# A change to a kernel

A Trainium2 kernel in raw Bass. Each change is traced through the code before it is run; then its result is given, and at the end why.

## The inputs

The reference program's inputs, by name, type and shape:

~~~text
L0_attn_x: float32 [2, 2048, 256]
L0_attn_Wq: float32 [256, 256]
L0_attn_bq: float32 [256]
L0_attn_Wk: float32 [256, 256]
L0_attn_bk: float32 [256]
L0_attn_Wv: float32 [256, 256]
L0_attn_bv: float32 [256]
L0_attn_Wo: float32 [256, 256]
L0_attn_bo: float32 [256]
L0_ffn_gamma_x: float32 [256]
L0_ffn_gamma_slot: float32 [256]
L0_ffn_slot_embeds: float32 [8, 128, 256]
L0_ffn_w1: float32 [256, 1024]
L0_ffn_w2: float32 [1024, 256]
L0_c: float32 [2, 256]
L0_wmod: float32 [256, 1536]
L1_attn_ln_gamma: float32 [256]
L1_attn_ln_beta: float32 [256]
L1_attn_W_in: float32 [256, 1160]
L1_attn_b_in: float32 [1160]
L1_attn_A_log: float32 [8]
L1_attn_D_skip: float32 [8]
L1_attn_dt_bias: float32 [8]
L1_attn_W_out: float32 [512, 256]
L1_attn_b_out: float32 [256]
L1_ffn_gate_w: float32 [16, 256]
L1_ffn_Wg: float32 [16, 512, 256]
L1_ffn_Wu: float32 [16, 512, 256]
L1_ffn_Wd: float32 [16, 256, 512]
L1_ffn_Ws_g: float32 [512, 256]
L1_ffn_Ws_u: float32 [512, 256]
L1_ffn_Ws_d: float32 [256, 512]
L1_c: float32 [2, 256]
L1_wmod: float32 [256, 1536]
~~~

## The kernel

This version passes the check below. Parts that the changes do not touch are left out, as marked.

~~~python
import concourse.bass as bass
from concourse import mybir
from contextlib import ExitStack
F32 = mybir.dt.float32
BF16 = mybir.dt.bfloat16
I32 = mybir.dt.int32
U32 = mybir.dt.uint32
ALU = mybir.AluOpType
FR = mybir.dt.float32r
ACT = mybir.ActivationFunctionType
AX = mybir.AxisListType.X
P = 128
B, T, C = 2, 2048, 256
# ... lines 14 to 16 left out
GT = 4
GW = GT * P
NG = NTB // GT
NMOD = 6
SA, CA, GA, SB, CB, GB = range(NMOD)
# ... lines 22 to 29 left out
    def sb(name, shape, dt=F32):
        return ctx.enter_context(nc.sbuf_tensor(name, shape, dt))
# ... lines 32 to 55 left out
        sb, ps, sem = setup(nc, ctx)
# ... lines 57 to 100 left out
def modulation(nc, m, b, block, ctx, layer):
    sb, ps, sem = setup(nc, ctx)
# ... lines 103 to 107 left out
    names = "rows_ps neg mag sgn sgn2 scaled gated stored".split()
# ... lines 109 to 111 left out
    def _(sp):
        sp.wait_ge(s["gated"], 1)
        sp.wait_ge(s["scaled"], 1)
# ... lines 115 to 136 left out
    def _(dve):
# ... lines 138 to 142 left out
        nc.vector.tensor_scalar_add(scales, scales, 1.0).then_inc(s["scaled"], 1)
# ... lines 144 to 150 left out
        nc.vector.tensor_tensor(gates, mag[:], sgn[:], ALU.mult).then_inc(s["gated"], 1)
# ... lines 152 to 188 left out
    sb, ps, sem = setup(nc, ctx)
# ... lines 190 to 213 left out
def finish_stats(nc, sems, m, n0, n1, eps=LN_EPS):
# ... lines 215 to 218 left out
    def vector():
        dve.tensor_tensor(mean, st[:, :, 1], st[:, :, 4], ALU.add).then_inc(a, 1)
        dve.tensor_tensor(tmp, st[:, :, 1], st[:, :, 4], ALU.subtract).then_inc(a, 1)
# ... lines 222 to 232 left out
def attention_projections(nc, m):
    with ExitStack() as ctx:
        sb, ps, sem = setup(nc, ctx)
# ... lines 236 to 243 left out
        normed, cols_ready, cols_copied, t_ready, t_copied, q_ready, q_copied, k_ready, k_copied, v_ready, v_copied = [
            sem("a_" + n) for n in ("normed", "cols_ready", "cols_copied", "t_ready", "t_copied", "q_ready", "q_copied",
# ... lines 246 to 248 left out
        def _(dve):
            nc.vector.memset(m.v[:, :, C:C + 1], 1.0)
            def normalise(i, b):
                for k in range(GT):
                    t = bass.ds(b * NTB + i * GT + k, 1)
                    nc.vector.tensor_scalar(h[:, b, k, :], m.x[:, t, :].squeeze(1), m.mean[:, t], m.rstd[:, t],
                                            ALU.subtract, ALU.mult).then_inc(normed, 1)
            def group(i, b, last):
                n = i * B + b + 1
                if not last:
                    if not (isinstance(i, int) and i == 0 and b == 0):
                        dve.wait_ge(t_ready, n - 1)
                    normalise(i + b, 1 - b)
                dve.wait_ge(k_ready, n)
                for o in range(CH):
                    ins = nc.vector.tensor_scalar(m.kT[:, o, bass.ds(b * T + i * GW, GW)], pk[:, o, :], m.kb[:, o:o + 1],
                                                  None, ALU.add)
                ins.then_inc(k_copied, 1)
                dve.wait_ge(v_ready, n)
                nc.vector.tensor_tensor(m.v[:, bass.ds(b * NTB + i * GT, GT), 0:C], pv[:], over(m.vrow[:, b], GT),
                                        ALU.add).then_inc(v_copied, 1)
            normalise(0, 0)
            group(0, 0, False)
            group(0, 1, False)
            with dve.Fori(1, NG - 1) as i:
                group(i, 0, False)
                group(i, 1, False)
            group(NG - 1, 0, False)
            group(NG - 1, 1, True)
        @block.scalar
        def _(act):
# ... lines 280 to 282 left out
            def copy_t(i, b):
                act.wait_ge(t_ready, i * B + b + 1)
                for o in range(CH):
                    last = nc.scalar.activation(hT[:, b, o], pT[:, o], ACT.Identity, scale=cols[:, b, CA, o:o + 1],
                                                bias=cols[:, b, SA, o:o + 1])
                last.then_inc(t_copied, 1)
            copy_t(0, 0)
            def group(i, b, last=False):
                act.wait_ge(q_ready, i * B + b + 1)
                for o in range(CH):
                    ins = nc.scalar.activation(m.qT[:, o, bass.ds(b * T + i * GW, GW)], pq[:, o, :], ACT.Identity,
                                               bias=m.qb[:, o:o + 1])
                ins.then_inc(q_copied, 1)
                if not last:
                    copy_t(i + b, 1 - b)
            with act.Fori(0, NG - 1) as i:
                group(i, 0)
                group(i, 1)
            group(NG - 1, 0)
            group(NG - 1, 1, True)
        @block.tensor
        def _(pe):
            def transposes(i, b):
                n = i * B + b + 1
                pe.wait_ge(normed, n * GT)
# ... lines 308 to 311 left out
                last.then_inc(t_ready, 1)
# ... lines 313 to 319 left out
            def group(i, b, last_one=False):
                n = i * B + b + 1
                pe.wait_ge(t_copied, n)
                for dst, wt, free, done in ((pq, m.wq, q_copied, q_ready), (pk, m.wk, k_copied, k_ready)):
                    pe.wait_ge(free, n - 1)
                    for o in range(CH):
                        for k in range(CH):
                            last = nc.tensor.matmul(dst[:, o, :], wt[:, k, o * P:(o + 1) * P], hT[:, b, k, :],
                                                    start=k == 0, stop=k == CH - 1)
                    last.then_inc(done, 1)
                if not last_one:
                    transposes(i + b, 1 - b)
                pe.wait_ge(v_copied, n - 1)
                for j in range(GT):
                    for k in range(CH):
                        last = nc.tensor.matmul(pv[:, j, :], hT[:, b, k, j * P:(j + 1) * P], m.wvo[:, b, k, :],
                                                start=k == 0, stop=k == CH - 1)
                last.then_inc(v_ready, 1)
            with pe.Fori(0, NG - 1) as i:
                group(i, 0)
                group(i, 1)
            group(NG - 1, 0)
            group(NG - 1, 1, True)
def attention(nc, m, w):
    scale = float(C) ** -0.5
    with ExitStack() as ctx:
        sb, ps, sem = setup(nc, ctx)
# ... lines 347 to 354 left out
        q_staged, s_ready, masked, max_done, nmax_done, exp_done, t_ready, t_copied, pv_done, rden_done, x_done = [
            sem("b_" + n) for n in ("q_staged", "s_ready", "masked", "max_done", "nmax_done", "exp_done", "t_ready",
                                    "t_copied", "pv_done", "rden_done", "x_done")]
# ... lines 358 to 364 left out
        first = [max(it - 1, 0) for it in range(NTB)]
        nkeys = [NTB - f for f in first]
        ngroups = [-(-n // GT) for n in nkeys]
        before = [sum(ngroups[:it]) for it in range(NTB + 1)]
# ... lines 369 to 371 left out
        def _(pool):
            with pool.Fori(0, B) as b:
# ... lines 374 to 380 left out
        def _(pe):
            def scores(b, it):
                pe.wait_ge(q_staged, b * NTB + it + 1)
                pe.wait_ge(exp_done, b * NTB + it)
                for g in range(ngroups[it]):
                    w = width(it, g)
                    for k in range(CH):
                        last = nc.tensor.matmul(pS[:, g * GW:g * GW + w], qs[:, it % 2, k, :],
                                                m.kT[:, k, bass.ds(b * T + first[it] * P + g * GW, w)],
                                                start=k == 0, stop=k == CH - 1)
                last.then_inc(s_ready, 1)
            def transposes(b, it, g, n):
# ... lines 393 to 396 left out
                last.then_inc(t_ready, 1)
            def values(b, it, g, n):
                pe.wait_ge(t_copied, b * before[-1] + n + 1)
                for j in range(width(it, g) // P):
                    last = nc.tensor.matmul(pO[:, it % 2, 0:C + 1], pT[:, n % 2, j * P:(j + 1) * P],
                                            m.v[:, bass.ds(b * NTB + first[it] + g * GT + j, 1), :].squeeze(1),
                                            start=g == 0 and j == 0, stop=g * GT + j == nkeys[it] - 1)
                last.then_inc(pv_done, 1)
            with pe.Fori(0, B) as b:
                scores(b, 0)
                for it in range(NTB):
# ... lines 408 to 410 left out
                    pe.wait_ge(x_done, b * NTB + max(it - 1, 0))
# ... lines 412 to 419 left out
        def _(act):
            def exps(b, it):
# ... lines 422 to 426 left out
                nc.scalar.activation(pr[:, it % 2, 0:nkeys[it] * P], pS[:, 0:nkeys[it] * P], ACT.Exp,
                                     bias=nmax[:, it % 2:it % 2 + 1], scale=scale).then_inc(exp_done, 1)
            def copies(b, it):
                for g in range(ngroups[it]):
                    n = before[it] + g
                    act.wait_ge(t_ready, b * before[-1] + n + 1)
# ... lines 433 to 435 left out
            with act.Fori(0, B) as b:
# ... lines 437 to 443 left out
        def _(dve):
            def maxima(b, it):
# ... lines 446 to 451 left out
                nc.vector.tensor_scalar(nmax[:, it % 2:it % 2 + 1], nmax[:, it % 2:it % 2 + 1], -scale, None,
                                        ALU.mult).then_inc(nmax_done, 1)
            def update(b, it):
# ... lines 455 to 459 left out
                nc.vector.scalar_tensor_tensor(out=xt, in0=pO[:, it % 2, 0:C], scalar=r, in1=xt,
                                               op0=ALU.mult, op1=ALU.add).then_inc(x_done, 1)
                dve.wait_ge(x_done, b * NTB + it + 1)
                nc.vector.bn_stats(m.st[:, bass.ds(b * NTB + it, 1), :].squeeze(1), xt)
            with dve.Fori(0, B) as b:
# ... lines 465 to 475 left out
def row_norms(nc, m, ss, clamped, powed, n, value, dve_side):
    if dve_side:
        nc.vector.tensor_scalar(ss, ss, 1e-24, None, ALU.max).then_inc(clamped, 1)
    else:
        nc.gpsimd.wait_ge(clamped, value)
        nc.gpsimd.tensor_tensor(ss, ss, m.neghalf[:, 0:n], ALU.pow).then_inc(powed, 1)
def slot_norms(nc, m, b, block, ctx):
    sb, ps, sem = setup(nc, ctx)
# ... lines 484 to 486 left out
    b.powed, b.gammaed = sem("s_powed"), sem("s_gammaed")
# ... lines 488 to 495 left out
    def _(pool):
        pool.wait_ge(b.half_set, 1)
        row_norms(nc, m, ss[:], clamped, b.powed, E, 1, False)
    @block.vector
    def _(dve):
        dve.wait_ge(squared, E)
        row_norms(nc, m, ss[:], clamped, b.powed, E, 1, True)
        nc.vector.tensor_scalar(b.gamma[:], b.gamma[:], float(C) ** 0.5, None, ALU.mult).then_inc(b.gammaed, 1)
        nc.vector.tensor_scalar(m.gx[:], m.gx[:], float(C) ** 0.5, None, ALU.mult)
def slot_embeddings(nc, m, b, block, ctx):
    sb, ps, sem = setup(nc, ctx)
    pT = ps("s_pT", [P, CH, GW])
    scaled, t_ready, t_copied = sem("s_scaled"), sem("s_t_ready"), sem("s_t_copied")
    @block.vector
    def _(dve):
        dve.wait_ge(b.powed, 1)
        dve.wait_ge(b.gammaed, 1)
        for t in range(E):
            nc.vector.scalar_tensor_tensor(out=b.se[:, t], in0=b.se[:, t], scalar=b.ss[:, t:t + 1], in1=b.gamma[:],
                                           op0=ALU.mult, op1=ALU.mult).then_inc(scaled, 1)
        for a in range(E // GT):
            dve.wait_ge(t_ready, a + 1)
            nc.vector.tensor_copy(m.seT[:, :, a * GW:(a + 1) * GW], pT[:]).then_inc(t_copied, 1)
    @block.tensor
    def _(pe):
        pe.wait_ge(b.shaped, 1)
        for a in range(E // GT):
            pe.wait_ge(scaled, (a + 1) * GT)
# ... lines 524 to 528 left out
            last.then_inc(t_ready, 1)
def soft_mixture(nc, m):
    with ExitStack() as ctx:
        sb, ps, sem = setup(nc, ctx)
# ... lines 533 to 548 left out
        hg = work[:].rearrange("p s (k c) -> p s k c", c=C)[:, :, 0:GT, :]
# ... lines 550 to 552 left out
        names = ("own stat0 stat1 stat2 stat3 stat4 normed scaled shifted squared clamped powed xn_done xT_ready xT_copied "
                 "l_ready max_done nmax_done exp_done raw_done t_ready t_copied_a t_copied_d sl_ready rsum_done sl_scaled "
                 "h_ready h_done y_ready y_done r_ready cmax_done cnmax_done cexp_done pt_ready pt_copied o_ready "
                 "crs_done x_done spread").split()
# ... lines 557 to 577 left out
        def _(pool):
            pool.wait_ge(s["stat2"], 1)
            with pool.Fori(0, B) as b:
                rstd = m.rstd[:, bass.ds(b * NTB, NTB)]
                nc.gpsimd.tensor_tensor(rstd, rstd, m.neghalf[:, 0:NTB], ALU.pow).then_inc(s["stat4"], 1)
                nc.gpsimd.tensor_copy(own, m.mod[:, bass.ds(b, 1), SB:CB + 1, :].squeeze(1)).then_inc(s["own"], 1)
                pool.wait_ge(s["own"], b + 1)
                for g in range(NG):
                    n = b * NG + g + 1
                    hb = hg[:, g % 2]
                    pool.wait_ge(s["scaled"], n)
                    nc.gpsimd.tensor_tensor(hb, hb, over(own[:, 0], GT), ALU.add).then_inc(s["shifted"], 1)
                    row_norms(nc, m, ss[:, g * GT:(g + 1) * GT], s["clamped"], s["powed"], GT, n, False)
        @block.vector
        def _(dve):
            st_vector()
            def normalise(b, g):
                for k in range(GT):
                    t = bass.ds(b * NTB + g * GT + k, 1)
                    nc.vector.tensor_scalar(hg[:, g % 2, k, :], m.x[:, t, :].squeeze(1), m.mean[:, t], m.rstd[:, t],
                                            ALU.subtract, ALU.mult).then_inc(s["normed"], 1)
                dve.wait_ge(s["own"], b + 1)
                dve.wait_ge(s["normed"], (b * NG + g + 1) * GT)
                nc.vector.tensor_tensor(hg[:, g % 2], hg[:, g % 2], over(own[:, 1], GT), ALU.mult).then_inc(s["scaled"], 1)
            def rows(b, g):
                n = b * NG + g + 1
                dve.wait_ge(s["squared"], n * GT)
                row_norms(nc, m, ss[:, g * GT:(g + 1) * GT], s["clamped"], s["powed"], GT, n, True)
                dve.wait_ge(s["powed"], n)
                for k in range(GT):
                    t = g * GT + k
                    nc.vector.scalar_tensor_tensor(out=xn[:, t, :], in0=hg[:, g % 2, k, :], scalar=ss[:, t:t + 1],
# ... lines 610 to 617 left out
            def copy_t(b, key):
                n = at[key]
                dve.wait_ge(s["t_ready"], b * len(seq) + n + 1)
# ... lines 621 to 634 left out
            with dve.Fori(0, B) as b:
                dve.wait_ge(s["o_ready"], b * NTB)
                dve.wait_ge(s["stat4"], b + 1)
# ... lines 638 to 668 left out
                def update(b, t):
# ... lines 670 to 674 left out
                    nc.vector.scalar_tensor_tensor(out=xt, in0=pO[:, t % 2, 0:C], scalar=r, in1=xt,
                                                   op0=ALU.mult, op1=ALU.add).then_inc(s["x_done"], 1)
                    dve.wait_ge(s["x_done"], n)
# ... lines 678 to 691 left out
        def _(act):
            def exps(b, et):
# ... lines 694 to 696 left out
                nc.scalar.activation(work[:, et % 2], pL[:], ACT.Exp, bias=nmax[:, et % 2:et % 2 + 1],
                                     accum_out=esum[:, et % 2:et % 2 + 1]).then_inc(s["exp_done"], 1)
                nc.scalar.copy(raw[:, et, :], pL[:]).then_inc(s["raw_done"], 1)
            def cexps(b, t):
# ... lines 701 to 704 left out
                nc.scalar.activation(pc[:, t % 2], pL[:, t % 2 * NS:(t % 2 + 1) * NS], ACT.Exp,
                                     bias=cmax[:, t % 2:t % 2 + 1], accum_out=csum[:, t % 2:t % 2 + 1]).then_inc(s["cexp_done"], 1)
# ... lines 707 to 709 left out
            with act.Fori(0, B) as b0:
                b = b0
                for g in range(NG):
                    n = b * NG + g + 1
                    act.wait_ge(s["shifted"], n)
                    for k in range(GT):
                        if g or k:
                            act.wait_ge(s["squared"], b * NTB + g * GT + k)
                        nc.scalar.activation(sq, hg[:, g % 2, k, :], ACT.Square,
# ... lines 719 to 725 left out
                for et in range(E):
                    b = fresh(act, b0)
                    for g in range(2):
                        n = at["exp", et, g]
                        act.wait_ge(s["t_ready"], b * len(seq) + n + 1)
# ... lines 731 to 747 left out
        def _(pe):
# ... lines 749 to 758 left out
            def transposes(b, key):
# ... lines 760 to 770 left out
                last.then_inc(s["t_ready"], 1)
# ... lines 772 to 778 left out
            with pe.Fori(0, B) as b0:
                b = b0
                for g in range(NG):
                    pe.wait_ge(s["xn_done"], b * NTB + (g + 1) * GT)
                    if g == 0:
                        pe.wait_ge(s["pt_copied"], b * NTB)
                        pe.wait_ge(s["x_done"], b * NTB)
# ... lines 786 to 801 left out
                    if et + 1 < E:
                        logits(b, et + 1)
                    pe.wait_ge(s["exp_done"], b * E + et + 1)
                    pe.wait_ge(s["sl_scaled"], b * E + max(et - 1, 0))
                    transposes(b, ("exp", et, 0))
                    for g in range(NG):
                        if g + 1 < NG:
                            transposes(b, ("exp", et, g + 1))
                        slots(b, et, g)
                    if et:
                        pe.wait_ge(s["sl_scaled"], b * E + et)
                        transposes(b, ("slots", et - 1, 0))
                pe.wait_ge(s["sl_scaled"], b * E + E)
                transposes(b, ("slots", E - 1, 0))
                b = fresh(pe, b0)
                await_copy(pe, b, len(seq) - 1)
                pe.wait_ge(s["raw_done"], b * E + E)
                for a in range(SH):
                    for j in range(HT):
                        n = b * SH * HT + a * HT + j
                        if a or j >= 4:
                            pe.wait_ge(s["h_done"], n - 3)
                        for k in range(CH):
                            last = nc.tensor.matmul(pL[:, j % 4 * 512:(j % 4 + 1) * 512], m.w1[:, k, j * P:(j + 1) * P],
                                                    slotsT[:, k, a * 512:(a + 1) * 512], start=k == 0, stop=k == CH - 1)
                        last.then_inc(s["h_ready"], 1)
                    pe.wait_ge(s["h_done"], b * SH * HT + (a + 1) * HT)
                    for e in range(4):
                        et = a * 4 + e
                        if et >= 2:
                            pe.wait_ge(s["y_done"], b * E + et - 1)
                        for j in range(HT):
                            last = nc.tensor.matmul(pO[:, et % 2, 0:C], hid[:, j, e * P:(e + 1) * P], m.w2[:, j, :],
                                                    start=j == 0, stop=j == HT - 1)
                        last.then_inc(s["y_ready"], 1)
                def by_token(b, t):
                    pe.wait_ge(s["cexp_done"], b * NTB + max(t - 1, 0))
                    for e in range(E):
                        o = t % 2 * NS + e * P
                        last = nc.tensor.transpose(pL[:, o:o + P], raw[:, e, t * P:(t + 1) * P], m.ident[:])
                    last.then_inc(s["r_ready"], 1)
                def combine(b, t):
                    pe.wait_ge(s["pt_copied"], b * NTB + t + 1)
                    pe.wait_ge(s["x_done"], b * NTB + max(t - 1, 0))
                    for e in range(E):
                        last = nc.tensor.matmul(pO[:, t % 2, 0:C], pcT[:, t % 2, e, :], proc[:, e, :], start=e == 0, stop=e == E - 1)
                    last.then_inc(s["o_ready"], 1)
                b = fresh(pe, b0)
                pe.wait_ge(s["y_done"], b * E + E)
                by_token(b, 0)
                for t in range(NTB):
                    b = fresh(pe, b0)
                    n = b * NTB + t + 1
                    if t + 1 < NTB:
                        by_token(b, t + 1)
                    pe.wait_ge(s["cexp_done"], n)
                    pe.wait_ge(s["pt_copied"], n - 1)
                    for e in range(E):
                        last = nc.tensor.transpose(pT[:, e // 4, e % 4 * P:(e % 4 + 1) * P], pc[:, t % 2, e * P:(e + 1) * P], m.ident[:])
                    last.then_inc(s["pt_ready"], 1)
                    if t:
                        combine(b, t - 1)
                combine(b, NTB - 1)
STATE, HEADS = 64, 8
INNER = 2 * C
HD = INNER // HEADS
PROJ = 2 * INNER + 2 * STATE + HEADS
ZX = 2 * INNER
DT0 = ZX + 2 * STATE
def least(v):
    return max(v, 0) if isinstance(v, int) else v
def state_inputs(nc, m, w):
    with ExitStack() as ctx:
        sb, ps, sem = setup(nc, ctx)
        hg, un = sb("e_hg", [P, B, GT, C]), sb("e_un", [P, B, GT, C])
        ug = sb("e_ug", [P, B, CH, GW])
        gated = sb("e_gated", [P, B, GT, C])
        wdt = sb("e_wdt", [P, CH, HEADS])
        gb = sb("e_gb", [P, 2, CH])
        bout = sb("e_bout", [P, C])
# ... lines 882 to 891 stand in the diff
        block = ctx.enter_context(nc.Block())
        st_vector, st_gpsimd = finish_stats(nc, [s[f"stat{i}"] for i in range(5)], m, 0, NT)
        @block.sync
        def _(sp):
            sp.dma_start(b3[:, 0], w["b_in"][0:DT0].partition_broadcast(3)).then_inc(s["b_in"], 16)
            sp.dma_start(wdt[:], w["W_in"][:, DT0:PROJ].rearrange("(h p) n -> p h n", p=P)).then_inc(s["loaded"], 16)
            sp.dma_start(gb[:], w["ln_cols"]).then_inc(s["loaded"], 16)
            sp.dma_start(bout[:], w["b_out"].partition_broadcast(P)).then_inc(s["loaded"], 16)
            sp.dma_start(bdt[:], w["b_in"][DT0:PROJ].partition_broadcast(P)).then_inc(s["loaded"], 16)
            sp.dma_start(bdt2[:], w["dt_bias"].partition_broadcast(P)).then_inc(s["loaded"], 16)
            sp.dma_start(m.win, w["W_in"][:, 0:DT0].rearrange("(h p) n -> p h n", p=P)).then_inc(s["w_in"], 16)
            sp.dma_start(m.wout[:], w["W_out"].rearrange("(h p) n -> p h n", p=P)).then_inc(s["w_in"], 16)
            with sp.Fori(0, NG) as i:
                for b in range(B):
                    sp.wait_ge(s["t_copied"], i * B + b + 1)
                    sp.dma_start(m.uT[:, :, bass.ds(b * T + i * GW, GW)], ug[:, b]).then_inc(u_out[b], 16)
            for b in range(B):
                sp.wait_ge(u_out[b], 16 * NG)
        def split_bias():
            v = nc.vector
            v.memset(m.ones3[:], 1.0)
            v.wait_ge(s["b_in"], 16)
            for k in range(2):
                v.tensor_copy(m.bb[:, k], b3[:, k]).then_inc(s["b0"], 1)
                v.wait_ge(s["b0"], k + 1)
                v.tensor_tensor(b3[:, k + 1], b3[:, k], m.bb[:, k], ALU.subtract).then_inc(s["b1"], 1)
                v.wait_ge(s["b1"], k + 1)
            i3 = m.ident[0:3, :]
            v.tensor_scalar(b3[:, 0], m.bb[:, 0], i3[:, 0:1], None, ALU.mult).then_inc(s["b2"], 1)
            v.wait_ge(s["b2"], 1)
            v.scalar_tensor_tensor(out=b3[:, 0], in0=m.bb[:, 1], scalar=i3[:, 1:2], in1=b3[:, 0],
                                   op0=ALU.mult, op1=ALU.add).then_inc(s["b3"], 1)
            v.wait_ge(s["b3"], 1)
            v.scalar_tensor_tensor(out=m.bb[:, 0], in0=b3[:, 2], scalar=i3[:, 2:3], in1=b3[:, 0],
                                   op0=ALU.mult, op1=ALU.add)
        def steps(eng, step):
            step(0, 0, 0, first=True)
            step(1, 0, 1)
            with eng.Fori(1, NG - 1) as i:
                step(i * B, i, 0)
                step(i * B + 1, i, 1)
            step(NG * B - 2, NG - 1, 0)
            step(NG * B - 1, NG - 1, 1, last=True)
        @block.gpsimd
        def _(pool):
            st_gpsimd()
            def shift(n, b):
                pool.wait_ge(s["scaled"], n + 1)
                nc.gpsimd.tensor_tensor(hg[:, b], hg[:, b], over(m.mod[:, b, SA, :], GT), ALU.add).then_inc(s["shifted"], 1)
            def step(n, i, b, first=False, last=False):
                if not last:
                    shift(n + 1, 1 - b)
                pool.wait_ge(s["var_done"], n + 1)
                nc.gpsimd.tensor_tensor(rs[:, b], rs[:, b], m.neghalf[:, 0:GT], ALU.pow).then_inc(s["powed"], 1)
                pool.wait_ge(s["kept"], n + 1)
                nc.gpsimd.tensor_tensor(gated[:, b], gated[:, b], over(m.mod[:, b, GA, :], GT), ALU.mult).then_inc(s["gated"], 1)
            shift(0, 0)
            steps(pool, step)
        @block.vector
        def _(dve):
            st_vector()
            split_bias()
            dve.wait_ge(s["stat4"], 1)
            def normalise(n, i, b):
                for k in range(GT):
                    t = bass.ds(b * NTB + i * GT + k, 1)
                    nc.vector.tensor_scalar(hg[:, b, k, :], m.x[:, t, :].squeeze(1), m.mean[:, t], m.rstd[:, t],
                                            ALU.subtract, ALU.mult).then_inc(s["normed"], 1)
                dve.wait_ge(s["normed"], (n + 1) * GT)
                nc.vector.tensor_tensor(hg[:, b], hg[:, b], over(m.mod[:, b, CA, :], GT), ALU.mult).then_inc(s["scaled"], 1)
            def finish(n, i, b):
# ... lines 963 to 968 stand in the diff
                                        bdt[:].unsqueeze(1).to_broadcast([P, GT, HEADS]), ALU.add).then_inc(s["d_done"], 1)
            def step(n, i, b, first=False, last=False):
                if not last:
                    if not first:
                        dve.wait_ge(s["kept"], n)
                        dve.wait_ge(s["un_done"], n * GT)
                    normalise(n + 1, i + b, 1 - b)
                dve.wait_ge(s["shifted"], n + 1)
                for k in range(GT):
                    nc.vector.bn_stats(st2[:, b, k, :], hg[:, b, k, :]).then_inc(s["st2"], 1)
                dve.wait_ge(s["st2"], (n + 1) * GT)
                if not (isinstance(n, int) and n < 2):
                    dve.wait_ge(s["x_done"], n - 1)
                nc.vector.tensor_tensor(gated[:, b], hg[:, b], over(bout[:], GT), ALU.add).then_inc(s["kept"], 1)
                for k in range(GT):
                    nc.vector.bn_aggr(mv[:, b, k, :], st2[:, b, k, :]).then_inc(s["mv"], 1)
                dve.wait_ge(s["mv"], (n + 1) * GT)
                nc.vector.tensor_scalar(rs[:, b], mv[:, b, :, 1], LN_EPS, None, ALU.add).then_inc(s["var_done"], 1)
# ... lines 987 to 999 stand in the diff
            dve.wait_ge(s["bias"], 1)
            steps(dve, step)
# ... lines 1002 to 1024 stand in the diff
            with pe.Fori(0, NG) as i:
                for b in range(B):
                    n = i * B + b + 1
                    pe.wait_ge(s["un_done"], n * GT)
                    for h in range(CH):
                        for k in range(GT):
                            last = nc.tensor.transpose(pT[:, b, h, k * P:(k + 1) * P], un[:, b, k, h * P:(h + 1) * P], m.ident[:])
                    last.then_inc(s["t_ready"], 1)
                    pe.wait_ge(s["t_copied"], n)
                    for k in range(GT):
                        for h in range(CH):
                            last = nc.tensor.matmul(pd[:, b, k * HEADS:(k + 1) * HEADS], ug[:, b, h, k * P:(k + 1) * P],
                                                    wdt[:, h, :], start=h == 0, stop=h == CH - 1)
                    last.then_inc(s["d_ready"], 1)
def decays(nc, m, w):
    with ExitStack() as ctx:
        sb, ps, sem = setup(nc, ctx)
        NC_ = NT * HEADS
        raw = m.dt[:].rearrange("p t h -> p (t h)")
        a, e, u, d, z, l, lw, dA, cum = [sb("f_" + n, [P, NC_]) for n in ("a", "e", "u", "d", "z", "l", "lw", "dA", "cum")]
        neg = sb("f_neg", [P, HEADS])
        cumT = sb("f_cumT", [P, 2, P])
        pc, psf, pt, pT = [ps("f_" + n, [P, 512]) for n in ("pc", "psf", "pt", "pT")]
        names = ("loaded a0 a1 a2 a3 a4 v0 v1 v2 v3 v4 v5 v6 v7 v8 cum_ready cum_copied t_ready t_copied wog wogh").split()
        s = {n: sem("f_" + n) for n in names}
        block = ctx.enter_context(nc.Block())
        dt, wdt, ecum, cums = [m.cs[:, :, k, :] for k in range(4)]
        tiles = lambda t: t.rearrange("p (t h) -> p t h", h=HEADS)
        @block.sync
        def _(sp):
            sp.dma_start(neg[:], w["A_log"].partition_broadcast(P)).then_inc(s["loaded"], 16)
            sp.wait_ge(s["t_copied"], 1)
            sp.dma_start(m.cum_dram.rearrange("(a p) t -> p a t", p=P), cumT[:]).then_inc(s["loaded"], 16)
            sp.wait_ge(s["loaded"], 32)
        @block.scalar
        def _(act):
            nc.scalar.activation(a[:], raw, ACT.Abs).then_inc(s["a0"], 1)
            act.wait_ge(s["a0"], 1)
            nc.scalar.activation(e[:], a[:], ACT.Exp, scale=-1.0).then_inc(s["a1"], 1)
            act.wait_ge(s["loaded"], 16)
            nc.scalar.activation(neg[:], neg[:], ACT.Exp).then_inc(s["a2"], 1)
            act.wait_ge(s["v0"], 1)
            nc.scalar.activation(lw[:], u[:], ACT.Ln).then_inc(s["a3"], 1)
            act.wait_ge(s["wog"], B)
            nc.scalar.copy(m.wogh[:], m.wog).then_inc(s["wogh"], 1)
            act.wait_ge(s["cum_ready"], 1)
            nc.scalar.activation(ecum, tiles(pc[:, 0:NC_]), ACT.Exp)
            nc.scalar.activation(m.etot[:].rearrange("p t h -> p (t h)"), pt[0:STATE, 0:NC_], ACT.Exp)
            nc.scalar.activation(z[:], psf[:, 0:NC_], ACT.Exp).then_inc(s["a4"], 1)
        @block.vector
        def _(dve):
            for b in range(B):
                nc.vector.scalar_tensor_tensor(out=m.wog[:, b], in0=m.wout[:], scalar=0.5, in1=over(m.mod[:, b, GA, :], INNER // P),
                                               op0=ALU.mult, op1=ALU.mult).then_inc(s["wog"], 1)
            dve.wait_ge(s["a1"], 1)
            nc.vector.tensor_scalar_add(u[:], e[:], 1.0).then_inc(s["v0"], 1)
            dve.wait_ge(s["v0"], 1)
            nc.vector.tensor_scalar_add(d[:], u[:], -1.0).then_inc(s["v1"], 1)
            dve.wait_ge(s["v1"], 1)
            nc.vector.tensor_scalar(z[:], d[:], 0.0, None, ALU.is_equal).then_inc(s["v2"], 1)
            dve.wait_ge(s["v2"], 1)
            nc.vector.tensor_tensor(d[:], d[:], z[:], ALU.add).then_inc(s["v3"], 1)
            dve.wait_ge(s["v3"], 1)
            nc.vector.reciprocal(d[:], d[:]).then_inc(s["v4"], 1)
            nc.vector.tensor_tensor(z[:], z[:], e[:], ALU.mult).then_inc(s["v4"], 1)
            dve.wait_ge(s["v4"], 2)
            nc.vector.tensor_tensor(d[:], d[:], e[:], ALU.mult).then_inc(s["v5"], 1)
            dve.wait_ge(s["a3"], 1)
            dve.wait_ge(s["v5"], 1)
            nc.vector.tensor_tensor(l[:], lw[:], d[:], ALU.mult).then_inc(s["v6"], 1)
            dve.wait_ge(s["v6"], 1)
            nc.vector.tensor_tensor(l[:], l[:], z[:], ALU.add).then_inc(s["v6"], 1)
            dve.wait_ge(s["v6"], 2)
            nc.vector.scalar_tensor_tensor(out=dt, in0=tiles(raw), scalar=0.0, in1=tiles(l[:]),
                                           op0=ALU.max, op1=ALU.add).then_inc(s["v7"], 1)
            dve.wait_ge(s["a2"], 1)
            dve.wait_ge(s["v7"], 1)
            nc.vector.scalar_tensor_tensor(out=tiles(dA[:]), in0=dt, scalar=-1.0,
                                           in1=neg[:].unsqueeze(1).to_broadcast([P, NT, HEADS]),
                                           op0=ALU.mult, op1=ALU.mult).then_inc(s["v8"], 1)
            nc.vector.tensor_tensor(m.winl[:], m.win, m.winh[:].bitcast(F32), ALU.subtract)
# ... lines 1106 to 1111 left out
            nc.vector.tensor_tensor(m.wogl[:], m.wog, m.wogh[:].bitcast(F32), ALU.subtract)
            dve.wait_ge(s["t_ready"], 1)
            nc.vector.tensor_copy(cumT[:].rearrange("p a t -> p (a t)"), pT[:, 0:2 * P]).then_inc(s["t_copied"], 1)
        @block.tensor
        def _(pe):
# ... lines 1117 to 1123 left out
            last.then_inc(s["t_ready"], 1)
def state_space(nc, m, w):
    with ExitStack() as ctx:
        sb, ps, sem = setup(nc, ctx)
# ... lines 1128 to 1141 left out
        pz, px, pbc, pbt, py, pi, pst, pyT = [ps("g_p" + n, [P, 512]) for n in ("z", "x", "bc", "bt", "y", "i", "st", "yT")]
        po = pyT[:, 0:C]
        names = ("loaded ip_ready bc_copied xs_copied th_done bt_ready bt_copied g_ready gm_done "
                 "zr_done lcm_done le_done m_done dtx_done xw_done xD_done i_ready st_ready y_ready "
                 "t1_done t2_done y_done hs_done h_done yg_done yT_ready yh_done yl_done o_ready x_done uh_done ul_done "
# ... lines 1147 to 1152 left out
        def jobs(eng, step):
            step(None, (0, 0), (0, 1))
            step((0, 0), (0, 1), (1, 0))
            with eng.Fori(1, NTB - 1) as i:
# ... lines 1157 to 1164 left out
        def after(job):
            i, b = job
            return None if b and isinstance(i, int) and i == NTB - 1 else (i + b, 1 - b)
        @block.sync
        def _(sp):
            sp.dma_start(dskip[:], w["D_skip"].partition_broadcast(P)).then_inc(s["loaded"], 16)
            def stage(i, b):
                n = i * B + b
                t = b * NTB + i
                if not (isinstance(i, int) and i == 0):
# ... lines 1175 to 1184 left out
            with sp.Fori(1, NTB) as i:
# ... lines 1186 to 1188 left out
        def _(pool):
# ... lines 1190 to 1205 left out
            pool.wait_ge(s["loaded"], 16)
# ... lines 1207 to 1214 left out
        def _(act):
            def high(job):
                i, b = job
                n = num(job)
                if not (isinstance(i, int) and i == 0):
                    act.wait_ge(s["ip_ready"], n - 1)
                nc.scalar.copy(uh[:, b], m.uT[:, :, bass.ds((b * NTB + i) * P, P)]).then_inc(s["uh_done"], 1)
            def evacuate(job):
# ... lines 1223 to 1230 left out
                nc.scalar.activation(th[:], pz[:], ACT.Tanh, scale=0.5).then_inc(s["th_done"], 1)
# ... lines 1232 to 1260 left out
        def _(dve):
            nc.vector.memset(H[:], 0.0)
            def low(job):
# ... lines 1264 to 1266 left out
                if not (isinstance(i, int) and i == 0):
                    dve.wait_ge(s["ip_ready"], n - 1)
                nc.vector.tensor_tensor(ul[:, b], m.uT[:, :, bass.ds((b * NTB + i) * P, P)], uh[:, b].bitcast(F32),
                                        ALU.subtract).then_inc(s["ul_done"], 1)
# ... lines 1271 to 1284 left out
            def decay(job):
# ... lines 1286 to 1289 left out
                for h in range(HEADS):
                    nc.vector.tensor_scalar(dd[:, h, :], cumb[:, b, h, :], cs[:, b, 3, h:h + 1], 0.0,
                                            ALU.subtract, ALU.min).then_inc(s["lcm_done"], 1)
            def y_low(job):
                dve.wait_ge(s["yh_done"], num(job) + 1)
                nc.vector.tensor_tensor(yl[:].rearrange("p k t -> p (k t)"), pyT[:],
                                        yh[:].rearrange("p k t -> p (k t)").bitcast(F32), ALU.subtract).then_inc(s["yl_done"], 1)
# ... lines 1297 to 1321 left out
            def finish(job):
# ... lines 1323 to 1327 left out
                nc.vector.tensor_tensor(xt, xt, po, ALU.add).then_inc(s["x_done"], 1)
                dve.wait_ge(s["x_done"], n + 1)
# ... lines 1330 to 1344 left out
        def _(pe):
# ... lines 1346 to 1375 left out
            def step(prev, cur, nxt):
                if nxt:
                    project(nxt)
                if prev:
# ... lines 1380 to 1382 left out
                    pe.wait_ge(s["x_done"], n)
# ... lines 1384 to 1425 left out
def routing_scores(nc, m, w):
    with ExitStack() as ctx:
        sb, ps, sem = setup(nc, ctx)
# ... lines 1429 to 1437 left out
        names = ("loaded stat0 stat1 stat2 stat3 stat4 normed scaled shifted t_ready t_copied g_ready mx_done lg_done ex_done "
# ... lines 1439 to 1443 left out
        def tiles(n):
            first = n % B * NTB + n // B * GT
            return slice(first, first + GT)
        @block.sync
        def _(sp):
            sp.dma_start(gw[:], w["gate_wT"].rearrange("(h p) n -> p h n", p=P)).then_inc(s["loaded"], 16)
# ... lines 1450 to 1458 left out
        def _(pool):
            st_gpsimd()
            for n in range(NJ):
                hb = hx[:, n % NBUF, :, 0:C]
                pool.wait_ge(s["scaled"], n + 1)
                nc.gpsimd.tensor_tensor(hb, hb, over(m.mod[:, n % B, SB, :], GT), ALU.add).then_inc(s["shifted"], 1)
        @block.vector
        def _(dve):
            st_vector()
            dve.wait_ge(s["stat4"], 1)
            def normalise(n):
                if n >= NBUF:
                    dve.wait_ge(rows_out[n % NBUF], n // NBUF * 16)
                for k in range(GT):
                    t = slice(tiles(n).start + k, tiles(n).start + k + 1)
                    nc.vector.tensor_scalar(hx[:, n % NBUF, k, 0:C], m.x[:, t, :].squeeze(1), m.mean[:, t], m.rstd[:, t],
                                            ALU.subtract, ALU.mult).then_inc(s["normed"], 1)
                dve.wait_ge(s["normed"], (n + 1) * GT)
                hb = hx[:, n % NBUF, :, 0:C]
                nc.vector.tensor_tensor(hb, hb, over(m.mod[:, n % B, CB, :], GT), ALU.mult).then_inc(s["scaled"], 1)
            col = lambda t, n: t[:, n % 2].unsqueeze(2).to_broadcast([P, GT, EX])
            def centre(n):
# ... lines 1481 to 1484 left out
                nc.vector.tensor_tensor(lg[:, n % 2], pl, col(mx, n), ALU.subtract).then_inc(s["lg_done"], 1)
# ... lines 1486 to 1511 left out
        def _(act):
            def copy_t(n):
                act.wait_ge(s["t_ready"], n + 1)
# ... lines 1515 to 1524 left out
        def _(pe):
            def transposes(n):
                pe.wait_ge(s["shifted"], n + 1)
# ... lines 1528 to 1532 left out
                last.then_inc(s["t_ready"], 1)
# ... lines 1534 to 1551 left out
            pe.wait_ge(s["loaded"], 16)
# ... lines 1553 to 1560 left out
def shared_and_choice(nc, m, w, out):
    with ExitStack() as ctx:
        sb, ps, sem = setup(nc, ctx)
# ... lines 1564 to 1600 left out
        def groups(eng, group):
            with eng.Fori(0, SEARCHED // B) as i:
                for b in range(B):
                    group(i * B + b, i, b)
            for g in range(SEARCHED // B * B, NJ):
                group(g, g // B, g % B)
        @block.sync
        def _(sp):
            def group(g, i, b):
                sp.wait_ge(s["ob_done"], g + 1)
                sp.dma_start(out.rearrange("(t p) c -> p t c", p=P)[:, bass.ds(b * NTB + i * GT, GT), :],
                             ob[:, b]).then_inc(stored[b], 16)
            groups(sp, group)
# ... lines 1614 to 1631 left out
        def _(act):
            def group(g, i, b):
                for f in range(FT):
                    n = g * FT + f
                    act.wait_ge(s["gu_ready"], n + 1)
                    act.wait_ge(s["hid_done"], n - 1) if (f >= 2) else act.wait_ge(s["hid_done"], g * FT)
                    nc.scalar.activation(act_g[:, f % 2], pg[:, f % 2], ACT.Gelu).then_inc(s["gelu_done"], 1)
                    if isinstance(g, int) and g == NJ - 1:
                        places(f)
            def places(c):
                act.wait_ge(s["R0"], (c + 1) * NTB // CHUNKS * B)
                one = merged(part(R, c)[:, :, :, 1, :])
                nc.scalar.activation(one, one, ACT.Copy, scale=lid[:]).then_inc(s["R1"], 1)
            act.wait_ge(s["io"], 2)
            groups(act, group)
        @block.tensor
        def _(pe):
            def group(g, i, b):
                at = g if isinstance(g, int) else None
                for f in range(FT):
                    n = g * FT + f
                    if f >= 2:
                        pe.wait_ge(s["hid_done"], n - 1)
                    else:
                        pe.wait_ge(s["hid_done"], g * FT)
                    for dst, wt in ((pg, m.wg), (pu, m.wu)):
                        for k in range(CH):
                            last = nc.tensor.matmul(dst[:, f % 2], wt[:, k, f * P:(f + 1) * P],
                                                    m.hT[:, k, bass.ds(b * T + i * GW, GW)], start=k == 0, stop=k == CH - 1)
                    last.then_inc(s["gu_ready"], 1)
                    if at == NJ - 2 and f == 0:
                        by_token()
                    if at == NJ - 1 and f == FT - 1:
                        products()
                pe.wait_ge(s["hid_done"], (g + 1) * FT)
                pe.wait_ge(s["ga_done"], g)
                for t in range(GT):
                    for f in range(FT):
                        last = nc.tensor.matmul(po[:, t], hid[:, b, f, t * P:(t + 1) * P], m.wd[:, f, :],
                                                start=f == 0, stop=f == FT - 1)
                last.then_inc(s["o_ready"], 1)
# ... lines 1673 to 1686 left out
            groups(pe, group)
# ... lines 1688 to 1690 left out
        def _(dve):
# ... lines 1692 to 1762 left out
            def group(g, i, b):
                at = g if isinstance(g, int) else None
                for f in range(FT):
                    n = g * FT + f
                    dve.wait_ge(s["gelu_done"], n + 1)
                    dve.wait_ge(s["o_ready"], g)
                    v.tensor_tensor(hid[:, b, f], act_g[:, f % 2], pu[:, f % 2], ALU.mult).then_inc(s["hid_done"], 1)
                    if at is None or at < SEARCHED:
                        search(g * PER + f)
                    elif at == SEARCHED:
                        choose(f)
                    elif at == NJ - 2 and f == 1:
                        digits()
                    elif at == NJ - 2 and f == 2:
                        upper_table(0)
                    elif at == NJ - 2 and f == 3:
                        lower_table(0)
                    elif at == NJ - 1 and f == 0:
                        lower_table(2)
                    elif at == NJ - 1 and f == 1:
                        upper_table(3)
                    elif at == NJ - 1 and f == 2:
                        lower_table(3)
                if at is None or at < SEARCHED:
                    for j in range(FT, PER):
                        search(g * PER + j)
                if at == NJ - 2:
                    upper_table(1)
                    lower_table(1)
                    upper_table(2)
                if at == NJ - 1:
                    lists()
                dve.wait_ge(s["o_ready"], g + 1)
                if not (isinstance(i, int) and i == 0):
                    dve.wait_ge(stored[b], 16 * i)
                v.tensor_tensor(ob[:, b], po[:], over(m.mod[:, b, GB, :], GT), ALU.mult).then_inc(s["ga_done"], 1)
                dve.wait_ge(s["ga_done"], g + 1)
                v.tensor_tensor(ob[:, b], ob[:, b], m.x[:, bass.ds(b * NTB + i * GT, GT), :], ALU.add).then_inc(s["ob_done"], 1)
            groups(dve, group)
            dve.wait_ge(s["x_ready"], 1)
            v.tensor_copy(m.idx[:], pX)
def experts(nc, m, w, out):
    with ExitStack() as ctx:
        sb, ps, sem = setup(nc, ctx)
# ... lines 1807 to 1817 left out
        names = "t_ready xh_done xl_done wh_done wl_done gu_ready gelu_done hid_done hh_done hl_done o_ready eo_done score_kept".split()
# ... lines 1819 to 1824 left out
        def steps(eng, step):
            step(0, 0)
            step(0, 1)
            with eng.Fori(1, EX // 2 - 1) as i:
# ... lines 1829 to 1832 left out
        def early(i):
            return isinstance(i, int) and i == 0
        @block.sync
        def _(sp):
# ... lines 1837 to 1843 left out
            with sp.Fori(1, EX // 2) as i:
# ... lines 1845 to 1848 left out
        def _(pool):
            def gather(e):
                if e >= 2:
                    pool.wait_ge(s["t_ready"], e - 1)
# ... lines 1853 to 1871 left out
        def _(act):
            def rows_high(i, k):
                act.wait_ge(s["t_ready"], i * 2 + k + 1)
# ... lines 1875 to 1906 left out
        def _(dve):
            def rows_low(i, k):
                dve.wait_ge(s["xh_done"], i * 2 + k + 1)
                nc.vector.tensor_tensor(xl[:, k], pT[:], xh[:, k].bitcast(F32), ALU.subtract).then_inc(s["xl_done"], 1)
                nc.vector.tensor_copy(score[:, k], xe[:, k, :, C:ROW]).then_inc(s["score_kept"], 1)
            def weights_low(i, k, j):
                dve.wait_ge(s["wh_done"], (i * 2 + k) * 3 + j + 1)
                nc.vector.tensor_tensor(wl[:, k, j], wf[:, k, j], wh[:, k, j].bitcast(F32), ALU.subtract).then_inc(s["wl_done"], 1)
            def hidden_low(i, k, f):
                dve.wait_ge(s["hh_done"], (i * 2 + k) * FT + f + 1)
                nc.vector.tensor_tensor(hl[:, k, f], hid[:, f % 2], hh[:, k, f].bitcast(F32), ALU.subtract).then_inc(s["hl_done"], 1)
# ... lines 1918 to 1949 left out
        def _(pe):
            def rows(i, k):
# ... lines 1952 to 1958 left out
                last.then_inc(s["t_ready"], 1)
# ... lines 1960 to 1996 left out
        sb, ps, sem = setup(nc, ctx)
# ... lines 1998 to 2000 left out
        m.upto, m.after, m.ones = sb("upto", [P, P]), sb("after", [P, P]), sb("ones", [P, P])
# ... lines 2002 to 2085 left out
~~~

## The check

Each version is built for the chip and then run in the instruction-level simulator with its race detector on. The run must end, and the outputs must be finite and agree with the reference within bounds. A version can fail by a data race, a semaphore race, a deadlock, NaN or inf, wrong values, a read of memory that it has not written, or a refusal by the build. The simulator fills memory that was never written with NaN and refuses most reads of bytes that still belong to an earlier tile.

## Change 1, to the kernel above

~~~diff
--- before.py
+++ after.py
@@ -882,10 +882,10 @@
         b3 = sb("e_b3", [3, 3, DT0])
         bdt, bdt2 = sb("e_bdt", [P, HEADS]), sb("e_bdt2", [P, HEADS])
         st2, mv = sb("e_st2", [P, B, GT, 6]), sb("e_mv", [P, B, GT, 2])
-        rs = sb("e_rs", [P, B, GT])
+        rs, nm = sb("e_rs", [P, B, GT]), sb("e_nm", [P, B, GT])
         pT = ps("e_pT", [P, 2, CH, GW])
         pd = ps("e_pd", [P, 2, 512])
-        names = ("loaded bias stat0 stat1 stat2 stat3 stat4 normed scaled shifted st2 mv var_done powed un_done kept gated x_done t_ready "
+        names = ("loaded bias stat0 stat1 stat2 stat3 stat4 normed scaled shifted st2 mv var_done powed nm_done un_done kept gated x_done t_ready "
                  "t_copied d_ready d_done b_in w_in b0 b1 b2 b3").split()
         s = {n: sem("e_" + n) for n in names}
         u_out = [sem(f"e_u_out{b}") for b in range(B)]
@@ -963,6 +963,7 @@
                 xg = m.x[:, bass.ds(b * NTB + i * GT, GT), :]
                 dve.wait_ge(s["gated"], n + 1)
                 nc.vector.tensor_tensor(xg, xg, gated[:, b], ALU.add).then_inc(s["x_done"], 1)
+            def raw_dt(n, i, b):
                 dve.wait_ge(s["d_ready"], n + 1)
                 nc.vector.tensor_tensor(m.dt[:, bass.ds(b * NTB + i * GT, GT), :],
                                         pd[:, b, 0:GT * HEADS].rearrange("p (t h) -> p t h", h=HEADS),
@@ -987,13 +988,13 @@
                 if not first:
                     finish(n - 1, i - 1 + b, 1 - b)
                 dve.wait_ge(s["powed"], n + 1)
-                if not (isinstance(n, int) and n < 2):
-                    dve.wait_ge(s["t_ready"], n - 1)
-                for k in range(GT):
-                    nc.vector.tensor_scalar(un[:, b, k, :], hg[:, b, k, :], mv[:, b, k, 0:1], rs[:, b, k:k + 1],
-                                            ALU.subtract, ALU.mult).then_inc(s["un_done"], 1)
+                nc.vector.scalar_tensor_tensor(out=nm[:, b], in0=mv[:, b, :, 0], scalar=-1.0, in1=rs[:, b],
+                                               op0=ALU.mult, op1=ALU.mult).then_inc(s["nm_done"], 1)
+                if not first:
+                    raw_dt(n - 1, i - 1 + b, 1 - b)
                 if last:
                     finish(n, i, b)
+                    raw_dt(n, i, b)
             normalise(0, 0, 0)
             dve.wait_ge(s["loaded"], 80)
             nc.vector.tensor_tensor(bdt[:], bdt[:], bdt2[:], ALU.add).then_inc(s["bias"], 1)
@@ -1002,23 +1003,33 @@
         @block.scalar
         def _(act):
             act.wait_ge(s["loaded"], 80)
+            def normalised(i, b):
+                n = i * B + b
+                act.wait_ge(s["nm_done"], n + 1)
+                if not (isinstance(i, int) and i == 0):
+                    act.wait_ge(s["t_ready"], n - 1)
+                for k in range(GT):
+                    nc.scalar.activation(un[:, b, k, :], hg[:, b, k, :], ACT.Identity, scale=rs[:, b, k:k + 1],
+                                         bias=nm[:, b, k:k + 1]).then_inc(s["un_done"], 1)
             def group(i, b):
                 n = i * B + b + 1
                 act.wait_ge(s["t_ready"], n)
-                if not isinstance(i, int):
+                if not (isinstance(i, int) and i == 0):
                     act.wait_ge(u_out[b], 16 * i)
                     act.wait_ge(s["d_ready"], n - 2)
                 for h in range(CH):
                     last = nc.scalar.activation(ug[:, b, h, :], pT[:, b, h, :], ACT.Identity,
                                                 scale=gb[:, 0, h:h + 1], bias=gb[:, 1, h:h + 1])
                 last.then_inc(s["t_copied"], 1)
-            group(0, 0)
-            group(0, 1)
+            for b in range(B):
+                normalised(0, b)
+                group(0, b)
             act.wait_ge(s["w_in"], 32)
             nc.scalar.copy(m.winh[:], m.win)
             with act.Fori(1, NG) as i:
-                group(i, 0)
-                group(i, 1)
+                for b in range(B):
+                    normalised(i, b)
+                    group(i, b)
         @block.tensor
         def _(pe):
             pe.wait_ge(s["loaded"], 80)
~~~

### Trace

1. The hunks in order.
 - Allocation: adds `nm`, [P, B, GT] fp32, 2·4·4 = 32 bytes per partition, and the semaphore `nm_done`.
 - DVE `finish`: the part that waits on `d_ready`, reads `pd[:, b]` and writes `m.dt` becomes `raw_dt`.
 - DVE `step`: the four `un` writes and the `t_ready` wait go. A write of `nm[:, b]` is added, and `raw_dt(n - 1, ...)` now follows it. On the last trip `raw_dt(n, ...)` also runs.
 - ACT: `normalised(i, b)` waits on `nm_done` and `t_ready`, reads `hg`, `rs` and `nm`, writes `un`, and increments `un_done`. `group` rewords its first-trip test. The loops call `normalised` and then `group`.

2. Names and operands. `nm` is written by `scalar_tensor_tensor(out=nm[:, b], in0=mv[:, b, :, 0], scalar=-1.0, in1=rs[:, b], ...)`. All shapes are [P, 4], and all operands are fp32 in SBUF from partition 0, so the two SBUF inputs share a start quadrant. The activation takes `rs[:, b, k:k + 1]` and `nm[:, b, k:k + 1]`, both [P, 1] SBUF pointers; the Trainium skill's "ScalarE: Activation LUTs" states that scale and bias may be such pointers. The output `un` is SBUF fp32. The value is hg·rs + (−mean·rs), which is (hg − mean)·rs apart from rounding. The operands are legal and the algebra holds.

3. Are the inputs of `nm` landed? At DVE step n, `dve.wait_ge(s["mv"], (n + 1) * GT)` covers `mv`. `dve.wait_ge(s["powed"], n + 1)` covers Pool's in-place power on `rs`. Both stand ahead of the new instruction.

4. Are the inputs of `normalised` landed? For n = 0, ACT waits for `nm_done` ≥ 1. That increment sits on the DVE instruction itself, after DVE's waits on `powed` ≥ 1 and `shifted` ≥ 1. So `nm[0]`, Pool's `rs[0]` and Pool's shifted `hg[0]` all precede ACT's reads. At n = 5 the value is 6 and the chain is the same. `gb` is covered by `loaded` ≥ 80.

5. Does DVE overwrite `hg` while ACT still reads it? Step n calls `normalise(n + 1, ..., 1 - b)`, over the buffer of group n − 1. The waits are `kept` ≥ n and `un_done` ≥ n·GT.
 - Step 0: buffer 1 is fresh and needs no wait.
 - Step 1: `un_done` ≥ 4 means ACT finished group 0, which used buffer 0.
 - Step 5: `un_done` ≥ 20 means groups 0 to 4 are finished; group 4 used buffer 0, the target.
 - The last step writes no `hg`.
 `un_done` now comes from ACT, the actual reader, so the old wait still protects the right access.

6. Are `rs`, `nm` and `mv` overwritten early? Step n rewrites slot b, last used by group n − 2. In an ordinary step `un_done` ≥ n·GT has passed, covering groups up to n − 1. The last step, N = NG·B − 1, skips that wait. But step N − 1 already waited for `un_done` ≥ (N − 1)·GT, so groups 0 to N − 2 are done, and N − 2 is the one in that slot. ACT's group also waited for its `nm_done`, so the `nm` instruction's own reads of `mv` and `rs` are finished too.

7. The removed wait was DVE's `t_ready` ≥ n − 1, guarding `un[:, b]`. It moves to ACT: `act.wait_ge(s["t_ready"], n - 1)` when i is not the integer 0. At i = 1, b = 0, n = 2 and the wait is for 1: PE has transposed group 0, the previous user of slot 0. At n = 3 it waits for 2, group 1. In fact `group` for n − 1 already made ACT wait for `t_ready` ≥ n, which is stronger.

8. PE side. `pe.wait_ge(s["un_done"], n * GT)` with one-based n needs four ACT increments per group, and `normalised` gives four, each on its own activation. ACT is the only incrementer, so no foreign increment can meet the wait. Before rewriting `pT[b]`, PE has passed `t_copied` for the previous group, which covers ACT's older read of that slot.

9. Moving `raw_dt` later raises a question about `pd`: PE has no printed wait on `d_done`. Zero-based group n writes `pd[:, b]`, whose earlier reader is `raw_dt(n - 2)`. DVE issues that in step n − 1, while PE's group n needs `un_done` (n + 1)·GT, which needs `nm_done` n + 1 from step n.
 Take n = 2: `raw_dt(0)` is at the end of step 1, and the `nm` instruction of step 2 comes after it with many DVE instructions between. The PSUM page says the VectorE queue is strict FIFO, and the VectorE page says the next operation does not start until the pipe empties. The gap between the read and the increment is therefore closed by DVE order, and `nm_done` carries it through ACT to PE. The riskier neighbour is `raw_dt(n - 1)`, placed after `nm(n)`: it reads the other index of `pd`. Each index is 512 fp32, one 2 KiB bank, so group n does not touch that bank. Group n + 1 does, but waits for step n + 1's `nm`.

10. Could the new ACT order deadlock? DVE step 0 reaches `nm_done` = 1 without needing ACT. ACT runs `normalised(0)` to `un_done` = 4, PE transposes group 0, ACT copies it, and PE gives `d_ready` = 1.
 DVE step 1 needs `un_done` 4, which exists; `gated` 1, from Pool step 0 once `kept` is 1 and `shift(1)` has its `scaled` 2; then `powed` 2. It issues `nm`, then waits for `d_ready` 1. ACT's `normalised(1)` needs only `nm_done` 2.
 In a middle step n, ACT group n − 1 needs `nm_done` n, issued in the step before. The wait `d_ready` ≥ n inside `raw_dt(n - 1)` sits after `nm(n)` and needs only group n − 1. On the last step `raw_dt(n)` needs `d_ready` n + 1, and its `nm` has been issued above it. `u_out[b]` ≥ 16·i needs SP transfers that follow earlier `t_copied` values. `w_in` ≥ 32 depends on two loads SP starts before its loop. No cycle appears.

11. Remaining places. `ug[:, b]` keeps its `u_out[b]` and `d_ready` ≥ n − 2 waits, and the reworded test still skips them only for i = 0. `raw_dt(n - 1, i - 1 + b, 1 - b)` uses the same indices as `finish`: b = 0 gives group i − 1 of batch 1, and b = 1 gives group i of batch 0. Every group gets one `m.dt` write. `finish` keeps `gated` and `x_done` in the old order, so the `x_done` ≥ n − 1 wait before reusing `gated` is unaffected. The SBUF total cannot be formed; growth is 32 bytes.

12. Weighing: no fault was followed to a failure. The riskiest new access is ACT's read of `hg`, `rs` and `nm` beside DVE's rewriting; `dve.wait_ge(s["un_done"], n * GT)` closes it, including for the last step. The indirect `pd` ordering is next and rests on DVE order plus `nm_done`. The version should pass.

Verdict before the run: it passes the check (chance of passing: 91 in 100).

### Result

The version passed the check.

## Why change 1 passed

A near version deadlocked:

~~~text
DeadlockException: Deadlock detected!
simulate(): machine quiescent with 46 timeline(s) still parked — deadlock:
  core 0 I-13709: parked on SemWait { wait: SyncWait { sync_type: semaphore, id: 120, ant_name: Some("e_t_copied"), wait_mode: sem_ge_reg, wait_value: None, wait_reg: Some("SP_tmp_8082") }, receive_overhead_ns: 0 }
  core 0 I-8134: parked on SemWait { wait: SyncWait { sync_type: semaphore, id: 108, ant_name: Some("e_scaled"), wait_mode: sem_ge_reg, wait_value: None, wait_reg: Some("Pool_tmp_8131") }, receive_overhead_ns: 35 }
[cut]
~~~

From that version to this one:

~~~diff
--- before.py
+++ after.py
@@ -964,4 +964,5 @@
                 dve.wait_ge(s["gated"], n + 1)
                 nc.vector.tensor_tensor(xg, xg, gated[:, b], ALU.add).then_inc(s["x_done"], 1)
+            def raw_dt(n, i, b):
                 dve.wait_ge(s["d_ready"], n + 1)
                 nc.vector.tensor_tensor(m.dt[:, bass.ds(b * NTB + i * GT, GT), :],
@@ -990,6 +991,9 @@
                 nc.vector.scalar_tensor_tensor(out=nm[:, b], in0=mv[:, b, :, 0], scalar=-1.0, in1=rs[:, b],
                                                op0=ALU.mult, op1=ALU.mult).then_inc(s["nm_done"], 1)
+                if not first:
+                    raw_dt(n - 1, i - 1 + b, 1 - b)
                 if last:
                     finish(n, i, b)
+                    raw_dt(n, i, b)
             normalise(0, 0, 0)
             dve.wait_ge(s["loaded"], 80)
@@ -1018,19 +1022,13 @@
                                                 scale=gb[:, 0, h:h + 1], bias=gb[:, 1, h:h + 1])
                 last.then_inc(s["t_copied"], 1)
-            normalised(0, 0)
-            normalised(0, 1)
-            group(0, 0)
-            normalised(1, 0)
-            group(0, 1)
+            for b in range(B):
+                normalised(0, b)
+                group(0, b)
             act.wait_ge(s["w_in"], 32)
             nc.scalar.copy(m.winh[:], m.win)
-            with act.Fori(1, NG - 1) as i:
-                normalised(i, 1)
-                group(i, 0)
-                normalised(i + 1, 0)
-                group(i, 1)
-            normalised(NG - 1, 1)
-            group(NG - 1, 0)
-            group(NG - 1, 1)
+            with act.Fori(1, NG) as i:
+                for b in range(B):
+                    normalised(i, b)
+                    group(i, b)
         @block.tensor
         def _(pe):
~~~

The riskiest place is the loop among DVE, ACT and PE.

In the near version `finish` still held `dve.wait_ge(s["d_ready"], n + 1)` and stood ahead of the `nm` write. ACT ran `normalised(0, 0)`, then `normalised(0, 1)`, before `group(0, 0)`. The second call needs `nm_done` 2, from DVE step 1. That step first calls `finish(0, ...)`, which needs `d_ready` 1. PE gives that only after `t_copied` 1, which `group(0, 0)` raises, and ACT had not reached it: a cycle.

The message fits: SP is parked on `e_t_copied`, and Pool on `e_scaled`. Traced by hand, Pool's wait is likely step 2's `shift(3)`, needing `scaled` 4 while DVE is stuck in step 1. The DVE, ACT and PE waits are cut from the message.

This version breaks the cycle twice: `raw_dt(n - 1, ...)` now follows the `nm` write, and ACT pairs `normalised(0, b)` with `group(0, b)`. By the code either alone would open this cycle; neither alone was run.

Reuse of `hg`, `rs` and `nm` is held by `dve.wait_ge(s["un_done"], n * GT)`, whose increments now come from the ACT reader. The deciding rule comes from the code: a queue in program order must not wait for a result that needs its own later instruction.

The trace in hindsight. The forecast was right. Step 10 decided it: `nm(n)` precedes the `d_ready` wait, and ACT group n − 1 needs only `nm_done` n. It asked there whether the new ACT order could deadlock, though step 12 did not rank that among the riskiest places; its counts recompute.

Step 9 has one overstatement: "the next operation does not start until the pipe empties". The VectorE page adds that a next operation that is not held starts earlier. So the reuse of `pd` rests on DVE's in-order queue and on `nm_done`, which the later `nm` of step 2 raises and which reaches PE through ACT, with no printed wait on `d_done`. The pass shows that the race detector accepted that order; it does not settle it for the chip.

To carry over. When work moves to another engine, write out the first two trips of each queue and check that no wait ahead of a producing instruction, here `d_ready` ahead of `nm`, needs a result that the consumer gives only after that instruction.
